# A change to a kernel

A Trainium2 kernel in raw Bass. Each change is traced through the code before it is run; then its result is given, and at the end why.

## The inputs

The reference program's inputs, by name, type and shape:

~~~text
x: float32 [128, 128, 256]
adj: bool [128, 128, 128]
L0_gnn_Wq: float32 [256, 256]
L0_gnn_Wk: float32 [256, 256]
L0_gnn_Wv: float32 [256, 256]
L0_gnn_Wo: float32 [256, 256]
L0_gnn_bo: float32 [256]
L1_gnn_Wq: float32 [256, 256]
L1_gnn_Wk: float32 [256, 256]
L1_gnn_Wv: float32 [256, 256]
L1_gnn_Wo: float32 [256, 256]
L1_gnn_bo: float32 [256]
L2_gnn_Wq: float32 [256, 256]
L2_gnn_Wk: float32 [256, 256]
L2_gnn_Wv: float32 [256, 256]
L2_gnn_Wo: float32 [256, 256]
L2_gnn_bo: float32 [256]
L3_gnn_map_w: float32 [256, 256]
L3_gnn_map_b: float32 [256]
L3_gnn_q_w: float32 [256, 256]
L3_gnn_q_b: float32 [256]
L3_gnn_k_w: float32 [256, 256]
L3_gnn_k_b: float32 [256]
L3_gnn_gcn_map_w: float32 [256, 256]
L3_gnn_gcn_map_b: float32 [256]
L3_gnn_gcn_W: float32 [32, 32]
~~~

## The kernel

This version passes the check below. Parts that the changes do not touch are left out, as marked.

~~~python
from contextlib import ExitStack
import concourse.bass as bass
from concourse import mybir
F32 = mybir.dt.float32
F32R = mybir.dt.float32r
BF16 = mybir.dt.bfloat16
U8 = mybir.dt.uint8
I32 = mybir.dt.int32
ALU = mybir.AluOpType
ACT = mybir.ActivationFunctionType
AX_X = mybir.AxisListType.X
P = 128
STREAMS = 2
GB = 2
MASKED = 2.0 ** 100
LN_EPS = 1e-5
HI, LO = 0, 1
SPLIT_PRODUCTS = [(HI, HI), (HI, LO), (LO, HI)]
def build(nc, x, adj, attn_w, attn_bo, gcn_w, gcn_cols, gcn_tail, out):
    B, N, D = x.shape
    LAYERS = attn_w.shape[0]
    H, DH = 4, 64
    GH, DK = 8, 32
    DC = D // P
    NT = B // (GB * STREAMS)
    GF = GB * D
    THRESHOLD = 0.1
    GSCALE = float(DK) ** -0.5
    NORM2_MIN = 1e-16
    assert N == P and DC == 2 and H * DH == D and GH * DK == D
    WQ, WK, WV, WO = range(4)
    WM, WMQ, WMK, WG = range(4)
    RAW_MT, RAW_M, RAW_QT, RAW_KT = range(4)
    with ExitStack() as ctx:
        def sb(name, shape, dt=F32):
            return ctx.enter_context(nc.sbuf_tensor(name, shape, dt))
        def sem(name):
            return ctx.enter_context(nc.semaphore(name))
        def sems(name):
            return [sem(f"{name}{s}") for s in range(STREAMS)]
# ... lines 41 to 52 left out
        def per_stream(name, shape, dt=F32):
            return [sb(f"{name}{s}", shape, dt) for s in range(STREAMS)]
        stage = per_stream("stage", [P, GB, D])
        y_sum = per_stream("y_sum", [P, GF])
        x_keep = per_stream("x_keep", [P, GF])
        x_new = per_stream("x_new", [P, GF])
        xt = [[sb(f"xt_hi{s}", [P, DC, GB * N], F32R), sb(f"xt_lo{s}", [P, DC, GB * N], F32R)]
              for s in range(STREAMS)]
# ... lines 61 to 63 left out
        kt = per_stream("kt", [P, DC, GB * N])
        v_rows = per_stream("v_rows", [P, GF])
        probs_all = sb("probs_all", [P, STREAMS, GB * H * N])
        probs_t_all = sb("probs_t_all", [P, STREAMS, 2, GB * H * N])
        m_rows = per_stream("m_rows", [P, DC, GB * N])
# ... lines 69 to 71 left out
        mask_add = per_stream("mask_add", [P, GB, N], BF16)
        neg_max = per_stream("neg_max", [P, 8])
        row_sum = per_stream("row_sum", [P, GB, GH])
        gate_sum = per_stream("gate_sum", [P, GB, GH])
        out_t = per_stream("out_t", [P, DC, GB * N])
# ... lines 77 to 83 left out
        RG = 2
        probs = [probs_all[:, s].rearrange("p (b h j) -> p b h j", b=GB, h=H) for s in range(STREAMS)]
        gates_t = [[probs_t_all[:, s, half].rearrange("p (b h i) -> p b h i", b=GB, h=H) for half in range(2)]
                   for s in range(STREAMS)]
        probs_t = [gates_t[s][0] for s in range(STREAMS)]
        flat = {name: [v[s][:].rearrange("p c n -> p (c n)") for s in range(STREAMS)]
                for name, v in (("m", m_rows), ("sq", square), ("q", qt), ("k", kt))}
        psum = [ctx.enter_context(nc.psum_tensor(f"psum{s}", [P, 4, 512], F32)) for s in range(STREAMS)]
        SC0, SC1, WK0, WK1 = range(4)
        x_mid = nc.dram_tensor("x_mid", [B, N, D], F32, kind="Internal").ap()
        FREED, FULL = 1, 2
# ... lines 95 to 113 left out
        max_ready = [sems(f"max{b}_ready") for b in range(GB)]
        exp_ready = [sems(f"exp{b}_ready") for b in range(GB)]
        rcp_ready = [sems(f"rcp{b}_ready") for b in range(GB)]
        probs_ready = [sems(f"probs{b}_ready") for b in range(GB)]
        pt_psum = [sems(f"pt{b}_psum") for b in range(GB)]
        pt_ready = [sems(f"pt{b}_ready") for b in range(GB)]
# ... lines 120 to 133 left out
        g_pair_psum = sems("g_pair_psum")
        gate_ready = [sems(f"gate{b}_ready") for b in range(GB)]
        gt_psum = [sems(f"gt{b}_psum") for b in range(GB)]
        gt_ready = [sems(f"gt{b}_ready") for b in range(GB)]
# ... lines 138 to 142 left out
        ATTN_ITS = LAYERS * NT
        block = ctx.enter_context(nc.Block())
        def graphs(t, s):
            return bass.ds(t * (STREAMS * GB) + s * GB, GB)
        def credit(eng, *families):
            for family in families:
                for one in family:
                    eng.sem_inc(one, 1)
# ... lines 151 to 164 left out
            def store(t, it, s, target):
                sp.wait_ge(x_done[s], it + FULL)
                sp.wait_ge(stored[s], it * 16 + 16)
                sp.dma_start(target[graphs(t, s), :, :].rearrange("b n d -> n b d"),
                             x_new[s][:].rearrange("p (b d) -> p b d", b=GB)).then_inc(stored[s], 16)
            def load_raw(layer):
                if not isinstance(layer, int) or layer > 0:
                    sp.wait_ge(wo_split, layer)
                sp.dma_start(raw_w[:], attn_w[bass.ds(layer, 1)].rearrange("l m (c p) o -> p (l m) c o", p=P)) \
                  .then_inc(raw_loaded, 16)
            def load_bias(layer):
                for s in range(STREAMS):
                    sp.wait_ge(x_keep_ready[s], layer * NT + FREED)
                sp.dma_start(bias_rows[:], attn_bo[bass.ds(layer, 1)].rearrange("l p o -> p (l o)")) \
                  .then_inc(bias_loaded, 16)
            def store_both(layer, t):
                for s in range(STREAMS):
                    store(t, layer * NT + t, s, x_mid)
# ... lines 183 to 198 left out
            def load_graph_weights():
                sp.wait_ge(wo_split, LAYERS)
                sp.dma_start(raw_w[:], gcn_w[0:4].rearrange("m (c p) o -> p m c o", p=P)).then_inc(graph_raw_loaded, 16)
                sp.dma_start(raw_g[:], gcn_w[4].rearrange("(c p) o -> p c o", p=P)).then_inc(graph_raw_loaded, 16)
                sp.dma_start(cols[:], gcn_cols).then_inc(graph_raw_loaded, 16)
                sp.wait_ge(const_ready, 9)
                for r in range(P // DK):
                    sp.dma_start(tail_w[r * DK:(r + 1) * DK, r * DK:(r + 1) * DK], gcn_tail) \
                      .then_inc(graph_raw_loaded, 16)
# ... lines 208 to 212 left out
            def graph_load(t, s):
                sp.wait_ge(xt_psum[s], ATTN_ITS + t + FREED)
                sp.wait_ge(x_keep_ready[s], ATTN_ITS + FREED)
                sp.wait_ge(stored[s], (ATTN_ITS - NT + t) * 16 + 32)
                sp.dma_start(stage[s][:], x_mid[graphs(t, s), :, :].rearrange("b n d -> n b d")).then_inc(loaded[s], 16)
                sp.wait_ge(keep_ready[s], t + FREED)
                sp.wait_ge(mask_ready[s], ATTN_ITS + t + FREED)
                sp.dma_start(mask_words[s][:], adj[graphs(t, s), :, :].rearrange("b i j -> i b j")) \
                  .then_inc(mask_loaded[s], 16)
            def load_keep(t, s):
                sp.wait_ge(y_ready[s], ATTN_ITS + t + FREED)
                sp.dma_start(x_keep[s][:].rearrange("p (b d) -> p b d", b=GB),
                             x_mid[graphs(t, s), :, :].rearrange("b n d -> n b d")).then_inc(kept[s], 16)
# ... lines 226 to 259 left out
            def mask_term(it, s):
                landed, freed = it * 16 + 16, it + FREED
                pool.compute_val(landed)
                pool.compute_val(freed)
                pool.wait_ge(const_ready, 9)
                pool.wait_ge(mask_loaded[s], landed)
                pool.wait_ge(scores_psum[s], freed)
                pool.tensor_scalar(mask_add[s][:], mask_raw[s], -1.0, MASKED, ALU.add, ALU.mult) \
                    .then_inc(mask_ready[s], 1)
            def add_bias(it, s, layer):
                pool.wait_ge(bias_loaded, layer * 16 + 16)
                pool.wait_ge(loaded[s], it * 16 + 16)
                pool.wait_ge(y_ready[s], it + FREED)
                pool.tensor_tensor(x_keep[s][:].rearrange("p (b f) -> p b f", b=GB), stage[s][:],
                                   bias_rows[:].unsqueeze(1).to_broadcast([P, GB, D]), ALU.add) \
                    .then_inc(x_keep_ready[s], 1)
# ... lines 276 to 286 left out
            def attention(before, now, nxt, next_layer):
                for s, other, summed in ((0, 1, before), (1, 0, now)):
                    if nxt is not None:
                        mask_term(nxt, s)
                    if summed is not None:
                        norm_rows(summed, other)
                    if nxt is not None:
                        add_bias(nxt, s, next_layer)
# ... lines 295 to 320 left out
            def graph(now, nxt):
                for s in range(STREAMS):
                    if nxt is not None:
                        graph_masks(nxt, s)
                    if now is not None:
                        norm_rows(ATTN_ITS + now, s)
# ... lines 327 to 331 left out
        def _(pe):
            credit(pe, xt_psum, v_psum, scores_psum, *pt_psum, o_psum, wo_psum, g_pair_psum, *gt_psum)
            credit(pe, q_psum, k_psum, m_psum, ss_psum, g_out_psum, out_rows_psum)
            def split_product(dst, left, right):
                n = len(SPLIT_PRODUCTS) * DC
                for i, (a, b) in enumerate(SPLIT_PRODUCTS):
                    for c in range(DC):
                        k = i * DC + c
                        last = pe.matmul(dst, left[a](c), right[b](c), start=(k == 0), stop=(k == n - 1))
                return last
            def transpose_rows(s, bank, rows):
                for b in range(GB):
                    for c in range(DC):
                        o = c * GB * N + b * N
                        last = pe.transpose(psum[s][:, bank, o:o + N], rows[:, b, c * P:(c + 1) * P], ident[:])
                return last
            def project_t(s, bank, slot):
                for m in range(DC):
                    last = split_product(
                        psum[s][:, bank, m * GB * N:(m + 1) * GB * N],
                        [lambda c, w=w: w[:, slot, c, m * P:(m + 1) * P] for w in w_part],
                        [lambda c, v=v: v[:, c, :] for v in xt[s]])
                return last
            def project_rows(s, bank, left, slot):
                for b in range(GB):
                    last = split_product(
                        psum[s][:, bank, b * D:(b + 1) * D],
                        [lambda c, v=v: v[:, c, b * N:(b + 1) * N] for v in left],
                        [lambda c, w=w: w[:, slot, c, :] for w in w_part])
                return last
            def transpose_x(it, s):
                pe.wait_ge(loaded[s], it * 16 + 16)
                transpose_rows(s, SC1, stage[s]).then_inc(xt_psum[s], 1)
            def project_qk(it, s, layer):
                pe.wait_ge(w_split, layer + 1)
                pe.wait_ge(xt_hi_ready[s], it + FULL)
                pe.wait_ge(xt_lo_ready[s], it + FULL)
                project_t(s, WK1, WQ).then_inc(q_psum[s], 1)
                project_t(s, WK0, WK).then_inc(k_psum[s], 1)
            def project_v(it, s):
                pe.wait_ge(ot_hi_ready[s], it + FREED)
                pe.wait_ge(ot_lo_ready[s], it + FREED)
                project_rows(s, SC0, xt[s], WV).then_inc(v_psum[s], 1)
# ... lines 375 to 392 left out
            def transpose_probs(it, s):
                for b in range(GB):
                    pe.wait_ge(probs_ready[b][s], it + FULL)
                    for h in range(H):
                        last = pe.transpose(psum[s][:, WK0 + b, h * N:(h + 1) * N], probs[s][:, b, h, :], ident[:])
                    last.then_inc(pt_psum[b][s], 1)
            def weighted_values(it, s):
# ... lines 400 to 409 left out
            def project_out(it, s, layer):
                pe.wait_ge(wo_split, layer + 1)
                pe.wait_ge(ot_hi_ready[s], it + FULL)
                pe.wait_ge(ot_lo_ready[s], it + FULL)
                project_rows(s, SC1, ot[s], WO).then_inc(wo_psum[s], 1)
            def attention(now, nxt, layer, next_layer):
                for s, other, ending in ((0, 1, now), (1, 0, nxt)):
                    if nxt is not None:
                        transpose_x(nxt, s)
                    if ending is not None:
                        scores(ending, other)
                    if now is not None:
                        weighted_values(now, s)
                    if nxt is not None:
                        project_qk(nxt, s, next_layer)
                    if now is not None:
                        project_out(now, s, layer)
                    if nxt is not None:
                        project_v(nxt, s)
                    if ending is not None:
                        transpose_probs(ending, other)
# ... lines 431 to 452 left out
            def graph_transpose_x(t, s):
                pe.wait_ge(loaded[s], (ATTN_ITS + t) * 16 + 16)
                transpose_rows(s, 3, stage[s]).then_inc(xt_psum[s], 1)
            def graph_project_m(t, s):
                pe.wait_ge(xt_hi_ready[s], ATTN_ITS + t + FULL)
                pe.wait_ge(xt_lo_ready[s], ATTN_ITS + t + FULL)
                project_t(s, 3, WM).then_inc(m_psum[s], 1)
            def graph_project_q(t, s):
                project_t(s, 0, WMQ).then_inc(q_psum[s], 1)
            def graph_project_k(t, s):
                project_t(s, 1, WMK).then_inc(k_psum[s], 1)
            def square_sums(t, s):
                pe.wait_ge(scaled_ready[s], t + FREED)
                pe.wait_ge(sq_ready[s], t + FULL)
                for c in range(DC):
                    last = pe.matmul(psum[s][:, 2, c * GB * N:(c + 1) * GB * N], head_ones[:], square[s][:, c, :],
                                     start=True, stop=True)
                last.then_inc(ss_psum[s], 1)
            def graph_values(t, s):
                pe.wait_ge(m_ready[s], t + FULL)
                project_rows(s, 3, xt[s], WG).then_inc(v_psum[s], 1)
            def graph_pairs(t, s, half):
                if half == 0:
                    pe.wait_ge(mask_ready[s], ATTN_ITS + t + FULL)
                    pe.wait_ge(q_ready[s], ATTN_ITS + t + FULL)
                    pe.wait_ge(k_ready[s], ATTN_ITS + t + FULL)
                    pe.wait_ge(n_ready[s], t + FULL)
                    pe.wait_ge(v_ready[s], ATTN_ITS + t + FULL)
                else:
                    for p in range(2):
                        pe.wait_ge(gt_ready[p][s], t * 2 + FULL)
                for r in range(4):
                    pe.matmul(psum[s][:, r, 0:GB * N].rearrange("p (b j) -> p b j", b=GB), ident_bf[:], mask_add[s][:],
                              start=True, stop=True)
                for left, right, base in ((qt, kt, 0), (m_rows, m_rows, GB * N)):
                    for b in range(GB):
                        for r in range(4):
                            rows, cols = slice(r * DK, (r + 1) * DK), slice(b * N, (b + 1) * N)
                            last = pe.matmul(psum[s][:, r, base + b * N:base + (b + 1) * N], left[s][rows, half, cols],
                                             right[s][rows, half, cols], start=False, stop=True, skip_group_check=True)
                last.then_inc(g_pair_psum[s], 1)
            def transpose_gates(t, s, half, p):
                pe.wait_ge(gate_ready[p][s], t * 2 + half + FULL)
                for i in range(4):
                    last = pe.transpose(psum[s][:, p, i * N:(i + 1) * N], probs[s][:, p, i, :], ident[:])
                last.then_inc(gt_psum[p][s], 1)
            def gated_values(t, s):
                for p in range(2):
                    pe.wait_ge(gt_ready[p][s], t * 2 + 1 + FULL)
                for half in range(2):
                    for b in range(GB):
                        for r in range(4):
                            p, q = divmod(r, 2)
                            v = b * D + (4 * half + r) * DK
                            o = (half * GB + b) * N
                            last = pe.matmul(psum[s][r * DK:(r + 1) * DK, 2, o:o + N], v_rows[s][:, v:v + DK],
                                             gates_t[s][half][:, p, q * GB + b, :], start=True, stop=True)
                last.then_inc(g_out_psum[s], 1)
            def transpose_out(t, s):
                pe.wait_ge(out_t_ready[s], t + FULL)
                for b in range(GB):
                    for c in range(DC):
                        o = b * D + c * P
                        last = pe.transpose(psum[s][:, 2, o:o + P], out_t[s][:, c, b * N:(b + 1) * N], ident[:])
                last.then_inc(out_rows_psum[s], 1)
            def graph(now, nxt):
                for s, other, ending in ((0, 1, now), (1, 0, nxt)):
                    if now is not None:
                        transpose_gates(now, s, 1, 0)
                        transpose_gates(now, s, 1, 1)
                    if nxt is not None:
                        graph_transpose_x(nxt, s)
                    if now is not None:
                        gated_values(now, s)
                    if nxt is not None:
                        graph_project_m(nxt, s)
                    if now is not None:
                        transpose_out(now, s)
                    if ending is not None:
                        transpose_gates(ending, other, 0, 0)
                    if nxt is not None:
                        graph_project_k(nxt, s)
                    if ending is not None:
                        transpose_gates(ending, other, 0, 1)
                    if nxt is not None:
                        square_sums(nxt, s)
                    if ending is not None:
                        graph_pairs(ending, other, 1)
                    if nxt is not None:
                        graph_project_q(nxt, s)
                        graph_values(nxt, s)
                        graph_pairs(nxt, s, 0)
            pe.wait_ge(const_ready, 9)
            attention(None, 0, 0, 0)
            attention(0, 1, 0, 0)
            with pe.Fori(0, LAYERS - 1) as layer:
                first, after = layer * NT, layer * NT + NT
                with pe.Fori(1, NT - 1) as t:
                    attention(first + t, first + t + 1, layer, layer)
                attention(after - 1, after, layer, layer + 1)
                attention(after, after + 1, layer + 1, layer + 1)
            first = (LAYERS - 1) * NT
            with pe.Fori(1, NT - 1) as t:
                attention(first + t, first + t + 1, LAYERS - 1, LAYERS - 1)
            attention(ATTN_ITS - 1, None, LAYERS - 1, None)
            for s in range(STREAMS):
                pe.wait_ge(y_ready[s], ATTN_ITS + FREED)
            fuse_weights()
            pe.wait_ge(fused_ready, 1)
            graph(None, 0)
            with pe.Fori(0, NT - 1) as t:
                graph(t, t + 1)
            graph(NT - 1, None)
        @block.scalar
        def _(act):
            credit(act, xt_hi_ready, v_ready, *exp_ready, pt_ready[1], ot_hi_ready, log_ready, rstd_ready,
                   m_ready, sq_ready, ss_log_ready, inv_norm_ready, out_t_ready, q_ready, gt_ready[1])
            def split_hi(it, s, bank):
                act.wait_ge(xt_psum[s], it + FULL)
                act.wait_ge(v_psum[s], it + FREED)
                act.activation(xt[s][HI][:].rearrange("p c n -> p (c n)"), psum[s][:, bank, :], ACT.Copy) \
                   .then_inc(xt_hi_ready[s], 1)
            def q_out(it, s):
                act.wait_ge(q_psum[s], it + FULL)
                act.wait_ge(scores_psum[s], it + FREED)
                act.activation(flat["q"][s], psum[s][:, WK1, :], ACT.Copy, scale=float(DH) ** -0.5) \
                   .then_inc(q_ready[s], 1)
            def v_out(it, s):
                act.wait_ge(v_psum[s], it + FULL)
                act.wait_ge(o_psum[s], it + FREED)
                act.activation(v_rows[s][:], psum[s][:, SC0, :], ACT.Copy).then_inc(v_ready[s], 1)
            def exps(it, s, b):
                act.wait_ge(max_ready[b][s], it + FULL)
                act.wait_ge(pt_psum[b][s], it + FREED)
                for h in range(H):
                    last = act.activation(probs[s][:, b, h, :], psum[s][:, SC0 + b, h * N:(h + 1) * N], ACT.Exp,
                                          bias=neg_max[s][:, b * H + h:b * H + h + 1],
                                          accum_out=row_sum[s][:, b, h:h + 1])
                last.then_inc(exp_ready[b][s], 1)
            def pt1(it, s):
                act.wait_ge(pt_psum[1][s], it + FULL)
                act.activation(probs_t[s][:, 1].rearrange("p h i -> p (h i)"), psum[s][:, WK1, :], ACT.Copy) \
                   .then_inc(pt_ready[1][s], 1)
            def ot_hi(it, s):
                act.wait_ge(o_psum[s], it + FULL)
                act.wait_ge(wo_psum[s], it + FREED)
                act.activation(ot[s][HI][:].rearrange("p c n -> p (c n)"), psum[s][:, SC0, :], ACT.Copy) \
                   .then_inc(ot_hi_ready[s], 1)
            def rstd_of(it, s):
                act.wait_ge(mv_ready[s], it + FULL)
                act.activation(log_var[s][:], mean_var[s][:, :, 1], ACT.Ln, bias=eps_col[:, 0:1]) \
                   .then_inc(log_ready[s], 1)
                act.wait_ge(log_ready[s], it + FULL)
                act.activation(rstd[s][:], log_var[s][:], ACT.Exp, scale=-0.5).then_inc(rstd_ready[s], 1)
            def attention(before, now, nxt):
                for s, other, ending, summed in ((0, 1, now, before), (1, 0, nxt, now)):
                    if now is not None:
                        pt1(now, s)
                    if nxt is not None:
                        split_hi(nxt, s, SC1)
                    if ending is not None:
                        exps(ending, other, 0)
                    if now is not None:
                        ot_hi(now, s)
                    if ending is not None:
                        exps(ending, other, 1)
                    if nxt is not None:
                        q_out(nxt, s)
                    if summed is not None:
                        rstd_of(summed, other)
                    if nxt is not None:
                        v_out(nxt, s)
            def m_out(t, s):
                act.wait_ge(m_psum[s], t + FULL)
                act.wait_ge(g_pair_psum[s], t * 2 + FREED)
                for c in range(DC):
                    last = act.activation(m_rows[s][:, c, :], psum[s][:, 3, c * GB * N:(c + 1) * GB * N], ACT.Identity,
                                          bias=cols[:, 0, c:c + 1])
                last.then_inc(m_ready[s], 1)
                act.wait_ge(m_ready[s], t + FULL)
                act.wait_ge(n_ready[s], t + FREED)
                act.activation(flat["sq"][s], flat["m"][s], ACT.Square).then_inc(sq_ready[s], 1)
            def graph_q(t, s):
                act.wait_ge(q_psum[s], ATTN_ITS + t + FULL)
                act.wait_ge(g_pair_psum[s], t * 2 + FREED)
                for c in range(DC):
                    last = act.activation(qt[s][:, c, :], psum[s][:, 0, c * GB * N:(c + 1) * GB * N], ACT.Identity,
                                          bias=fused_b[:, 0, c:c + 1])
                last.then_inc(q_ready[s], 1)
            def graph_k(t, s):
                act.wait_ge(k_psum[s], ATTN_ITS + t + FULL)
                act.wait_ge(g_pair_psum[s], t * 2 + FREED)
                for c in range(DC):
                    last = act.activation(kt[s][:, c, :], psum[s][:, 1, c * GB * N:(c + 1) * GB * N], ACT.Identity,
                                          bias=fused_b[:, 1, c:c + 1])
                last.then_inc(k_ready[s], 1)
            def inverse_norms(t, s):
                act.wait_ge(ss_ready[s], t + FULL)
                act.activation(flat["sq"][s], flat["sq"][s], ACT.Ln).then_inc(ss_log_ready[s], 1)
                act.wait_ge(ss_log_ready[s], t + FULL)
                act.activation(flat["sq"][s], flat["sq"][s], ACT.Exp, scale=-0.5).then_inc(inv_norm_ready[s], 1)
            def graph_exps(t, s, half, p):
                act.wait_ge(max_ready[p][s], ATTN_ITS + t * 2 + half + FULL)
                if half == 0:
                    act.wait_ge(y_ready[s], ATTN_ITS + t + FREED)
                else:
                    act.wait_ge(gt_psum[p][s], t * 2 + half + FREED)
                for q in range(2):
                    for b in range(GB):
                        i, h = q * GB + b, 4 * half + 2 * p + q
                        last = act.activation(probs[s][:, p, i, :], psum[s][:, 2 * p + q, b * N:(b + 1) * N], ACT.Exp,
                                              bias=neg_max[s][:, p * 4 + i:p * 4 + i + 1],
                                              accum_out=row_sum[s][:, b, h:h + 1])
                last.then_inc(exp_ready[p][s], 1)
            def gt1(t, s, half):
                act.wait_ge(gt_psum[1][s], t * 2 + half + FULL)
                act.activation(gates_t[s][half][:, 1].rearrange("p r i -> p (r i)"), psum[s][:, 1, :], ACT.Copy) \
                   .then_inc(gt_ready[1][s], 1)
            def out_copy(t, s):
                act.wait_ge(g_out_psum[s], t + FULL)
                act.wait_ge(out_rows_psum[s], t + FREED)
                act.activation(out_t[s][:].rearrange("p c n -> p (c n)"), psum[s][:, 2, :], ACT.Copy) \
                   .then_inc(out_t_ready[s], 1)
            def graph(now, nxt):
                for s, other, ending in ((0, 1, now), (1, 0, nxt)):
                    if ending is not None:
                        graph_exps(ending, other, 0, 0)
                    if now is not None:
                        gt1(now, s, 1)
                    if nxt is not None:
                        split_hi(ATTN_ITS + nxt, s, 3)
                    if ending is not None:
                        graph_exps(ending, other, 0, 1)
                    if now is not None:
                        out_copy(now, s)
                    if nxt is not None:
                        m_out(nxt, s)
                        graph_k(nxt, s)
                    if ending is not None:
                        gt1(ending, other, 0)
                    if nxt is not None:
                        inverse_norms(nxt, s)
                    if ending is not None:
                        graph_exps(ending, other, 1, 0)
                    if nxt is not None:
                        graph_q(nxt, s)
                    if ending is not None:
                        graph_exps(ending, other, 1, 1)
                    if now is not None:
                        rstd_of(ATTN_ITS + now, s)
            act.preload_act_table_set("natural_log_exp_and_others")
            act.wait_ge(ones_ready, 1)
            attention(None, None, 0)
            attention(None, 0, 1)
            with act.Fori(0, LAYERS - 1) as layer:
                first, after = layer * NT, layer * NT + NT
                with act.Fori(1, NT - 1) as t:
                    attention(first + t - 1, first + t, first + t + 1)
                attention(after - 2, after - 1, after)
                attention(after - 1, after, after + 1)
            first = (LAYERS - 1) * NT
            with act.Fori(1, NT - 1) as t:
                attention(first + t - 1, first + t, first + t + 1)
            attention(ATTN_ITS - 2, ATTN_ITS - 1, None)
            rstd_of(ATTN_ITS - 1, 1)
            act.wait_ge(graph_raw_loaded, 16 * 7)
            graph(None, 0)
            with act.Fori(0, NT - 1) as t:
                graph(t, t + 1)
            graph(NT - 1, None)
        @block.vector
        def _(dve):
            credit(dve, xt_lo_ready, *max_ready, *rcp_ready, *probs_ready, pt_ready[0], ot_lo_ready, y_ready, bn_ready,
                   mv_ready, ss_ready, n_ready, k_ready, *gate_ready, gt_ready[0], scale_step, scaled_ready)
            def split_lo(it, s, bank):
                dve.wait_ge(xt_hi_ready[s], it + FULL)
                dve.tensor_tensor(xt[s][LO][:].rearrange("p c n -> p (c n)"), psum[s][:, bank, :],
                                  xt[s][HI][:].rearrange("p c n -> p (c n)").bitcast(F32), ALU.subtract) \
                   .then_inc(xt_lo_ready[s], 1)
            def k_out(it, s):
                dve.wait_ge(k_psum[s], it + FULL)
                dve.wait_ge(scores_psum[s], it + FREED)
                dve.tensor_copy(flat["k"][s], psum[s][:, WK0, :]).then_inc(k_ready[s], 1)
            def maxima(it, s, b):
                dve.wait_ge(scores_psum[s], it + FULL)
                dve.wait_ge(exp_ready[b][s], it + FREED)
                dve.tensor_reduce(neg_max[s][:, b * H:(b + 1) * H],
                                  psum[s][:, SC0 + b, :].rearrange("p (h j) -> p h j", h=H),
                                  AX_X, ALU.max, negate=True).then_inc(max_ready[b][s], 1)
            def normalise(it, s, b):
                r = rcp[s][:, b * H:(b + 1) * H]
                dve.wait_ge(exp_ready[b][s], it + FULL)
                dve.reciprocal(r, row_sum[s][:, b, 0:H]).then_inc(rcp_ready[b][s], 1)
                dve.wait_ge(rcp_ready[b][s], it + FULL)
                dve.tensor_tensor(probs[s][:, b], probs[s][:, b], r.unsqueeze(2).to_broadcast([P, H, N]), ALU.mult) \
                   .then_inc(probs_ready[b][s], 1)
            def pt0(it, s):
                dve.wait_ge(pt_psum[0][s], it + FULL)
                dve.tensor_copy(probs_t[s][:, 0].rearrange("p h i -> p (h i)"), psum[s][:, WK0, :]) \
                   .then_inc(pt_ready[0][s], 1)
            def ot_lo(it, s):
                dve.wait_ge(ot_hi_ready[s], it + FULL)
                dve.tensor_tensor(ot[s][LO][:].rearrange("p c n -> p (c n)"), psum[s][:, SC0, :],
                                  ot[s][HI][:].rearrange("p c n -> p (c n)").bitcast(F32), ALU.subtract) \
                   .then_inc(ot_lo_ready[s], 1)
            def residual(it, s):
                dve.wait_ge(wo_psum[s], it + FULL)
                dve.wait_ge(x_keep_ready[s], it + FULL)
                dve.wait_ge(x_done[s], it + FREED)
                dve.tensor_tensor(y_sum[s][:], psum[s][:, SC1, :], x_keep[s][:], ALU.add).then_inc(y_ready[s], 1)
            def statistics(it, s):
                dve.wait_ge(y_ready[s], it + FULL)
                for b in range(GB):
                    last = dve.bn_stats(bn[s][:, b, :], y_sum[s][:, b * D:(b + 1) * D])
                last.then_inc(bn_ready[s], 1)
                dve.wait_ge(ones_ready, 1)
                dve.wait_ge(bn_ready[s], it + FULL)
                for b in range(GB):
                    last = dve.bn_aggr(mean_var[s][:, b, :], bn[s][:, b, :])
                last.then_inc(mv_ready[s], 1)
            def attention(before, now, nxt):
                for s, other, ending, summed in ((0, 1, now, before), (1, 0, nxt, now)):
                    if now is not None:
                        pt0(now, s)
                    if nxt is not None:
                        split_lo(nxt, s, SC1)
                    if ending is not None:
                        maxima(ending, other, 0)
                        maxima(ending, other, 1)
                    if summed is not None:
                        statistics(summed, other)
                    if ending is not None:
                        normalise(ending, other, 0)
                    if now is not None:
                        ot_lo(now, s)
                    if ending is not None:
                        normalise(ending, other, 1)
                    if nxt is not None:
                        k_out(nxt, s)
                    if now is not None:
                        residual(now, s)
            def split_weights(slots, count, done):
                hi = w_part[HI][:, slots].rearrange("p m c o -> p (m c o)")
                lo = w_part[LO][:, slots].rearrange("p m c o -> p (m c o)")
                raw = raw_w[:, slots].rearrange("p m c o -> p (m c o)")
                dve.tensor_copy(hi, raw).then_inc(w_hi_ready, 1)
                dve.wait_ge(w_hi_ready, count)
                dve.tensor_tensor(lo, raw, hi.bitcast(F32), ALU.subtract).then_inc(done, 1)
            def split_qkv(layer):
                dve.wait_ge(raw_loaded, layer * 16 + 16)
                for s in range(STREAMS):
                    dve.wait_ge(v_psum[s], layer * NT + FREED)
                split_weights(slice(WQ, WO), layer * 2 + 1, w_split)
            def split_out(layer):
                for s in range(STREAMS):
                    dve.wait_ge(wo_psum[s], layer * NT + FREED)
                split_weights(slice(WO, WO + 1), layer * 2 + 2, wo_split)
            def split_fused():
                bank = psum[0]
                dve.wait_ge(fused_psum, 1)
                flat_w = [w[:].rearrange("p m c o -> p m (c o)") for w in w_part]
                dve.tensor_copy(flat_w[HI][:, WM, :], raw_w[:, RAW_MT].rearrange("p c o -> p (c o)"))
                dve.tensor_scalar(flat_w[HI][:, WMQ, :], bank[:, 0, :], GSCALE, None, ALU.mult)
                dve.tensor_copy(flat_w[HI][:, WMK:WG + 1, :], bank[:, 1:3, :]).then_inc(fused_hi_ready, 1)
                for c in range(DC):
                    dve.tensor_scalar(fused_b[:, 0, c:c + 1], bank[:, 3, c:c + 1], cols[:, 1, c:c + 1], GSCALE,
                                      ALU.add, ALU.mult)
                dve.tensor_tensor(fused_b[:, 1, :], bank[:, 3, DC:2 * DC], cols[:, 2, :], ALU.add)
                dve.tensor_copy(bias_rows[:], bank[:, 3, P:P + D])
                dve.wait_ge(fused_hi_ready, 1)
                dve.tensor_tensor(flat_w[LO][:, WM, :], raw_w[:, RAW_MT].rearrange("p c o -> p (c o)"),
                                  flat_w[HI][:, WM, :].bitcast(F32), ALU.subtract)
                dve.scalar_tensor_tensor(flat_w[LO][:, WMQ, :], bank[:, 0, :], GSCALE,
                                         flat_w[HI][:, WMQ, :].bitcast(F32), ALU.mult, ALU.subtract)
                dve.tensor_tensor(flat_w[LO][:, WMK:WG + 1, :], bank[:, 1:3, :],
                                  flat_w[HI][:, WMK:WG + 1, :].bitcast(F32), ALU.subtract).then_inc(fused_ready, 1)
                dve.wait_ge(fused_ready, 1)
            def norm_guard(t, s):
                dve.wait_ge(ss_psum[s], t + FULL)
                dve.tensor_scalar(flat["sq"][s], psum[s][:, 2, :], NORM2_MIN, None, ALU.max).then_inc(ss_ready[s], 1)
            def normalised(t, s):
                dve.wait_ge(inv_norm_ready[s], t + FULL)
                dve.tensor_tensor(flat["m"][s], flat["m"][s], flat["sq"][s], ALU.mult).then_inc(n_ready[s], 1)
            def graph_v(t, s):
                dve.wait_ge(v_psum[s], ATTN_ITS + t + FULL)
                dve.wait_ge(g_out_psum[s], t + FREED)
                dve.tensor_tensor(v_rows[s][:].rearrange("p (b f) -> p b f", b=GB),
                                  psum[s][:, 3, :].rearrange("p (b f) -> p b f", b=GB),
                                  bias_rows[:].unsqueeze(1).to_broadcast([P, GB, D]), ALU.add).then_inc(v_ready[s], 1)
            def graph_maxima(t, s, half, p):
                dve.wait_ge(g_pair_psum[s], t * 2 + half + FULL)
                dve.wait_ge(exp_ready[p][s], ATTN_ITS + t * 2 + half + FREED)
                dve.tensor_reduce(neg_max[s][:, p * 4:(p + 1) * 4].rearrange("p (q b) -> p q b", q=2),
                                  psum[s][:, 2 * p:2 * p + 2, 0:GB * N].rearrange("p q (b j) -> p q b j", b=GB),
                                  AX_X, ALU.max, negate=True).then_inc(max_ready[p][s], 1)
            def gate(t, s, half, p):
                dve.wait_ge(exp_ready[p][s], ATTN_ITS + t * 2 + half + FULL)
                for q in range(2):
                    for b in range(GB):
                        i, h, o = q * GB + b, 4 * half + 2 * p + q, (GB + b) * N
                        last = dve.scalar_tensor_tensor(probs[s][:, p, i, :], psum[s][:, 2 * p + q, o:o + N], THRESHOLD,
                                                        probs[s][:, p, i, :], ALU.is_gt, ALU.mult,
                                                        accum_out=gate_sum[s][:, b, h:h + 1])
                last.then_inc(gate_ready[p][s], 1)
            def gt0(t, s, half):
                dve.wait_ge(gt_psum[0][s], t * 2 + half + FULL)
                dve.tensor_copy(gates_t[s][half][:, 0].rearrange("p r i -> p (r i)"), psum[s][:, 0, :]) \
                   .then_inc(gt_ready[0][s], 1)
            def output_scale(t, s):
                for b in range(GB):
                    dve.wait_ge(gate_ready[b][s], t * 2 + 1 + FULL)
                dve.tensor_tensor(total[s][:], gate_sum[s][:].rearrange("p b h -> p (b h)"),
                                  row_sum[s][:].rearrange("p b h -> p (b h)"), ALU.add).then_inc(scale_step[s], 1)
                dve.wait_ge(scale_step[s], t * 3 + FULL)
                dve.reciprocal(rcp[s][:], total[s][:]).then_inc(scale_step[s], 1)
                dve.wait_ge(scale_step[s], t * 3 + 1 + FULL)
                dve.wait_ge(keep_ready[s], t + FULL)
                dve.tensor_tensor(total[s][:].rearrange("p (b h) -> p b h", b=GB),
                                  rcp[s][:].rearrange("p (b h) -> p b h", b=GB),
                                  keep[s][:].to_broadcast([P, GB, GH]), ALU.mult).then_inc(scale_step[s], 1)
            def graph_output(t, s):
                scaled = probs_all[:, s, 0:GF]
                dve.wait_ge(scale_step[s], t * 3 + 2 + FULL)
                dve.wait_ge(out_rows_psum[s], t + FULL)
                dve.tensor_tensor(scaled.rearrange("p (h d) -> p h d", d=DK),
                                  psum[s][:, 2, :].rearrange("p (h d) -> p h d", d=DK),
                                  total[s][:].unsqueeze(2).to_broadcast([P, GB * GH, DK]), ALU.mult) \
                   .then_inc(scaled_ready[s], 1)
                dve.wait_ge(scaled_ready[s], t + FULL)
                dve.wait_ge(kept[s], t * 16 + 16)
                dve.wait_ge(x_done[s], ATTN_ITS + t + FREED)
                dve.scalar_tensor_tensor(y_sum[s][:], scaled, 0.0, x_keep[s][:], ALU.max, ALU.add) \
                   .then_inc(y_ready[s], 1)
            def graph(now, nxt):
                for s, other, ending in ((0, 1, now), (1, 0, nxt)):
                    if ending is not None:
                        graph_maxima(ending, other, 0, 0)
                        graph_maxima(ending, other, 0, 1)
                    if now is not None:
                        gt0(now, s, 1)
                    if nxt is not None:
                        split_lo(ATTN_ITS + nxt, s, 3)
                    if ending is not None:
                        gate(ending, other, 0, 0)
                    if now is not None:
                        output_scale(now, s)
                    if ending is not None:
                        gate(ending, other, 0, 1)
                    if now is not None:
                        graph_output(now, s)
                    if ending is not None:
                        gt0(ending, other, 0)
                    if nxt is not None:
                        norm_guard(nxt, s)
                        normalised(nxt, s)
                    if now is not None:
                        statistics(ATTN_ITS + now, s)
                    if ending is not None:
                        graph_maxima(ending, other, 1, 0)
                        graph_maxima(ending, other, 1, 1)
                        gate(ending, other, 1, 0)
                    if nxt is not None:
                        graph_v(nxt, s)
                    if ending is not None:
                        gate(ending, other, 1, 1)
            dve.memset(eps_col[:], LN_EPS).then_inc(ones_ready, 1)
            split_qkv(0)
            split_out(0)
            attention(None, None, 0)
            attention(None, 0, 1)
            with dve.Fori(0, LAYERS - 1) as layer:
                first, after = layer * NT, layer * NT + NT
                with dve.Fori(1, NT - 1) as t:
                    attention(first + t - 1, first + t, first + t + 1)
                split_qkv(layer + 1)
                attention(after - 2, after - 1, after)
                split_out(layer + 1)
                attention(after - 1, after, after + 1)
            first = (LAYERS - 1) * NT
            with dve.Fori(1, NT - 1) as t:
                attention(first + t - 1, first + t, first + t + 1)
            attention(ATTN_ITS - 2, ATTN_ITS - 1, None)
            statistics(ATTN_ITS - 1, 1)
            dve.wait_ge(graph_raw_loaded, 16 * 7)
            for c in range(DC):
                last = dve.tensor_copy(gb_wide[:, c, :], cols[:, 3, c:c + 1].to_broadcast([P, P]))
            last.then_inc(gb_wide_ready, 1)
            for s in range(STREAMS):
                dve.wait_ge(x_keep_ready[s], ATTN_ITS + FREED)
            split_fused()
            graph(None, 0)
            with dve.Fori(0, NT - 1) as t:
                graph(t, t + 1)
            graph(NT - 1, None)
def kernel(x, adj, **w):
    import numpy as np
    import concourse.bacc as bacc
    from concourse.bass_utils import run_bass_kernel_spmd
    def arr(name):
        return np.asarray(w[name])
    x = np.ascontiguousarray(np.asarray(x))
    D = x.shape[2]
    P = 128
    attn = range(3)
    arrays = {
        "x": x,
        "adj": np.ascontiguousarray(np.asarray(adj)).view(np.int32),
        "attn_w": np.stack([np.stack([arr(f"L{l}_gnn_{m}") for m in ("Wq", "Wk", "Wv", "Wo")]) for l in attn]),
        "attn_bo": np.ascontiguousarray(np.broadcast_to(np.stack([arr(f"L{l}_gnn_bo") for l in attn])[:, None], (3, P, D))),
        "gcn_w": np.stack([arr("L3_gnn_map_w").T, arr("L3_gnn_map_w"), arr("L3_gnn_q_w").T, arr("L3_gnn_k_w").T,
                           arr("L3_gnn_gcn_map_w")]),
        "gcn_cols": np.ascontiguousarray(np.stack([arr(f"L3_gnn_{b}") for b in ("map_b", "q_b", "k_b", "gcn_map_b")])
                                         .reshape(4, D // P, P).transpose(2, 0, 1)),
        "gcn_tail": np.ascontiguousarray(arr("L3_gnn_gcn_W").T),
    }
    nc = bacc.Bacc("TRN2", target_bir_lowering=False, num_devices=1)
    args = [nc.dram_tensor(f"in_{n}", a.shape, mybir.dt.from_np(a.dtype), kind="ExternalInput").ap()
            for n, a in arrays.items()]
    out = nc.dram_tensor("out", x.shape, F32, kind="ExternalOutput").ap()
    build(nc, *args, out)
    r = run_bass_kernel_spmd(nc, [{f"in_{n}": a for n, a in arrays.items()}], core_ids=[0])
    return r.results[0]["out"]
~~~

## The check

Each version is built for the chip and then run in the instruction-level simulator with its race detector on. The run must end, and the outputs must be finite and agree with the reference within bounds. A version can fail by a data race, a semaphore race, a deadlock, NaN or inf, wrong values, a read of memory that it has not written, or a refusal by the build. The simulator fills memory that was never written with NaN and refuses most reads of bytes that still belong to an earlier tile.

## Change 1, to the kernel above

~~~diff
--- before.py
+++ after.py
@@ -519,6 +519,9 @@
                 for s, other, ending in ((0, 1, now), (1, 0, nxt)):
                     if now is not None:
                         transpose_gates(now, s, 1, 0)
+                    if ending is not None:
+                        graph_pairs(ending, other, 0)
+                    if now is not None:
                         transpose_gates(now, s, 1, 1)
                     if nxt is not None:
                         graph_transpose_x(nxt, s)
@@ -541,7 +544,6 @@
                     if nxt is not None:
                         graph_project_q(nxt, s)
                         graph_values(nxt, s)
-                        graph_pairs(nxt, s, 0)
             pe.wait_ge(const_ready, 9)
             attention(None, 0, 0, 0)
             attention(0, 1, 0, 0)
@@ -629,6 +631,7 @@
                     last = act.activation(m_rows[s][:, c, :], psum[s][:, 3, c * GB * N:(c + 1) * GB * N], ACT.Identity,
                                           bias=cols[:, 0, c:c + 1])
                 last.then_inc(m_ready[s], 1)
+            def m_square(t, s):
                 act.wait_ge(m_ready[s], t + FULL)
                 act.wait_ge(n_ready[s], t + FREED)
                 act.activation(flat["sq"][s], flat["m"][s], ACT.Square).then_inc(sq_ready[s], 1)
@@ -660,10 +663,9 @@
                 for q in range(2):
                     for b in range(GB):
                         i, h = q * GB + b, 4 * half + 2 * p + q
-                        last = act.activation(probs[s][:, p, i, :], psum[s][:, 2 * p + q, b * N:(b + 1) * N], ACT.Exp,
-                                              bias=neg_max[s][:, p * 4 + i:p * 4 + i + 1],
-                                              accum_out=row_sum[s][:, b, h:h + 1])
-                last.then_inc(exp_ready[p][s], 1)
+                        act.activation(probs[s][:, p, i, :], psum[s][:, 2 * p + q, b * N:(b + 1) * N], ACT.Exp,
+                                       bias=neg_max[s][:, p * 4 + i:p * 4 + i + 1],
+                                       accum_out=row_sum[s][:, b, h:h + 1]).then_inc(exp_ready[p][s], 1)
             def gt1(t, s, half):
                 act.wait_ge(gt_psum[1][s], t * 2 + half + FULL)
                 act.activation(gates_t[s][half][:, 1].rearrange("p r i -> p (r i)"), psum[s][:, 1, :], ACT.Copy) \
@@ -675,31 +677,31 @@
                    .then_inc(out_t_ready[s], 1)
             def graph(now, nxt):
                 for s, other, ending in ((0, 1, now), (1, 0, nxt)):
+                    if now is not None:
+                        graph_exps(now, s, 1, 1)
+                        gt1(now, s, 1)
+                    if nxt is not None:
+                        split_hi(ATTN_ITS + nxt, s, 3)
                     if ending is not None:
                         graph_exps(ending, other, 0, 0)
                     if now is not None:
-                        gt1(now, s, 1)
-                    if nxt is not None:
-                        split_hi(ATTN_ITS + nxt, s, 3)
+                        out_copy(now, s)
                     if ending is not None:
                         graph_exps(ending, other, 0, 1)
-                    if now is not None:
-                        out_copy(now, s)
                     if nxt is not None:
                         m_out(nxt, s)
+                        m_square(nxt, s)
+                    if ending is not None:
+                        gt1(ending, other, 0)
+                    if nxt is not None:
                         graph_k(nxt, s)
-                    if ending is not None:
-                        gt1(ending, other, 0)
-                    if nxt is not None:
                         inverse_norms(nxt, s)
+                    if now is not None:
+                        rstd_of(ATTN_ITS + now, s)
                     if ending is not None:
                         graph_exps(ending, other, 1, 0)
                     if nxt is not None:
                         graph_q(nxt, s)
-                    if ending is not None:
-                        graph_exps(ending, other, 1, 1)
-                    if now is not None:
-                        rstd_of(ATTN_ITS + now, s)
             act.preload_act_table_set("natural_log_exp_and_others")
             act.wait_ge(ones_ready, 1)
             attention(None, None, 0)
@@ -841,15 +843,15 @@
                                   bias_rows[:].unsqueeze(1).to_broadcast([P, GB, D]), ALU.add).then_inc(v_ready[s], 1)
             def graph_maxima(t, s, half, p):
                 dve.wait_ge(g_pair_psum[s], t * 2 + half + FULL)
-                dve.wait_ge(exp_ready[p][s], ATTN_ITS + t * 2 + half + FREED)
+                dve.wait_ge(exp_ready[p][s], ATTN_ITS + (t * 2 + half) * 4 + FREED)
                 dve.tensor_reduce(neg_max[s][:, p * 4:(p + 1) * 4].rearrange("p (q b) -> p q b", q=2),
                                   psum[s][:, 2 * p:2 * p + 2, 0:GB * N].rearrange("p q (b j) -> p q b j", b=GB),
                                   AX_X, ALU.max, negate=True).then_inc(max_ready[p][s], 1)
             def gate(t, s, half, p):
-                dve.wait_ge(exp_ready[p][s], ATTN_ITS + t * 2 + half + FULL)
                 for q in range(2):
                     for b in range(GB):
                         i, h, o = q * GB + b, 4 * half + 2 * p + q, (GB + b) * N
+                        dve.wait_ge(exp_ready[p][s], ATTN_ITS + (t * 2 + half) * 4 + i + FULL)
                         last = dve.scalar_tensor_tensor(probs[s][:, p, i, :], psum[s][:, 2 * p + q, o:o + N], THRESHOLD,
                                                         probs[s][:, p, i, :], ALU.is_gt, ALU.mult,
                                                         accum_out=gate_sum[s][:, b, h:h + 1])
@@ -870,7 +872,7 @@
                 dve.tensor_tensor(total[s][:].rearrange("p (b h) -> p b h", b=GB),
                                   rcp[s][:].rearrange("p (b h) -> p b h", b=GB),
                                   keep[s][:].to_broadcast([P, GB, GH]), ALU.mult).then_inc(scale_step[s], 1)
-            def graph_output(t, s):
+            def output_rows(t, s):
                 scaled = probs_all[:, s, 0:GF]
                 dve.wait_ge(scale_step[s], t * 3 + 2 + FULL)
                 dve.wait_ge(out_rows_psum[s], t + FULL)
@@ -878,6 +880,8 @@
                                   psum[s][:, 2, :].rearrange("p (h d) -> p h d", d=DK),
                                   total[s][:].unsqueeze(2).to_broadcast([P, GB * GH, DK]), ALU.mult) \
                    .then_inc(scaled_ready[s], 1)
+            def output_sum(t, s):
+                scaled = probs_all[:, s, 0:GF]
                 dve.wait_ge(scaled_ready[s], t + FULL)
                 dve.wait_ge(kept[s], t * 16 + 16)
                 dve.wait_ge(x_done[s], ATTN_ITS + t + FREED)
@@ -885,36 +889,40 @@
                    .then_inc(y_ready[s], 1)
             def graph(now, nxt):
                 for s, other, ending in ((0, 1, now), (1, 0, nxt)):
+                    if now is not None:
+                        graph_maxima(now, s, 1, 1)
+                    if ending is not None:
+                        normalised(ending, other)
+                    if now is not None:
+                        gate(now, s, 1, 0)
+                    if ending is not None:
+                        graph_v(ending, other)
+                    if now is not None:
+                        gate(now, s, 1, 1)
+                        gt0(now, s, 1)
                     if ending is not None:
                         graph_maxima(ending, other, 0, 0)
+                    if nxt is not None:
+                        split_lo(ATTN_ITS + nxt, s, 3)
+                    if ending is not None:
                         graph_maxima(ending, other, 0, 1)
-                    if now is not None:
-                        gt0(now, s, 1)
-                    if nxt is not None:
-                        split_lo(ATTN_ITS + nxt, s, 3)
-                    if ending is not None:
                         gate(ending, other, 0, 0)
                     if now is not None:
                         output_scale(now, s)
                     if ending is not None:
                         gate(ending, other, 0, 1)
                     if now is not None:
-                        graph_output(now, s)
+                        output_rows(now, s)
                     if ending is not None:
                         gt0(ending, other, 0)
+                    if now is not None:
+                        output_sum(now, s)
                     if nxt is not None:
                         norm_guard(nxt, s)
-                        normalised(nxt, s)
                     if now is not None:
                         statistics(ATTN_ITS + now, s)
                     if ending is not None:
                         graph_maxima(ending, other, 1, 0)
-                        graph_maxima(ending, other, 1, 1)
-                        gate(ending, other, 1, 0)
-                    if nxt is not None:
-                        graph_v(nxt, s)
-                    if ending is not None:
-                        gate(ending, other, 1, 1)
             dve.memset(eps_col[:], LN_EPS).then_inc(ones_ready, 1)
             split_qkv(0)
             split_out(0)
~~~

### Trace

1. The diff, hunk by hunk.
 - PE `graph`: `graph_pairs(.., 0)` leaves the end of phase `(nxt, s)` and runs as `(ending, other)` one phase later, between the two half-1 `transpose_gates`. It writes all four banks of `psum[other]`.
 - ACT `m_out`: its Square becomes `m_square`.
 - ACT `graph_exps`: `exp_ready[p][s]` rises after each of the four activations instead of once.
 - ACT `graph`: new order; `graph_exps(.., 1, 1)` crosses into the next phase and `rstd_of` moves earlier.
 - DVE `graph_maxima` and `gate`: new `exp_ready` thresholds, the latter waited per `i`.
 - DVE `graph_output` splits into `output_rows` and `output_sum`; `scaled` is defined in both.
 - DVE `graph`: `normalised`, `graph_v`, `graph_maxima(.., 1, 1)` and both half-1 gates cross into the next phase.

2. Are the moved calls complete? In `graph(None, 0)`, phase s=0 has no `ending`. Phase s=1 has `ending=0, other=0`, so PE runs pairs(0, stream 0, 0) and DVE runs `normalised(0, 0)` and `graph_v(0, 0)`. In `graph(0, 1)`, phase s=0 handles (0, stream 1) and phase s=1 handles (1, stream 0). In `graph(NT - 1, None)`, phase 0 handles (NT-1, stream 1) and phase 1 has no `ending`. The deferred half-1 gates use `now`: stream 0 in phase 0, stream 1 in phase 1, the last graph included. Each runs once per graph and stream.

3. `exp_ready` counts. One credit plus ATTN_ITS attention increments gives ATTN_ITS+1 at graph entry. Call n = 2t+half adds four. Maxima for n=0 waits for ATTN_ITS+1, for n=1 ATTN_ITS+5, and for the last, n=2NT-1, ATTN_ITS+8NT-3: all earlier exps each time. Gate i waits for ATTN_ITS+4n+i+2, which is exactly exps 0 to i complete. ACT alone increments, in FIFO order, so the counts agree.

4. PSUM before the moved half-0 pairs. `q_ready` and `k_ready` close banks 0 and 1, `n_ready` follows `norm_guard` on bank 2, and `v_ready` closes bank 3. The wait on `mask_ready` is retained. The matmuls on stream `other` do not touch the banks used by the adjacent gate transposes of stream `s`. Half 1 still waits for both `gt_ready`.

5. Other bank reuse. Bank 3 for the next x is written after `transpose_gates(now, s, 1, 1)` has waited for `gate_ready[1]`, whose last gate has waited for all four exps. Banks 0 and 1 are reused for q and k after `gated_values` has waited for both half-1 `gt_ready`. Bank 2 for square sums waits for `scaled_ready[s] >= t + FREED`. These reuses have waits.

6. SBUF after the splits. `m_square` keeps `m_ready` at t+FULL and `n_ready` at t+FREED. `output_sum` keeps `scaled_ready`, `kept` and `x_done`. `scaled` covers 512 columns, the p=0 half of `probs`; the next half-0 exps wait for `y_ready` at ATTN_ITS+t+FREED, hence for the previous `output_sum`. `total` is read by `output_rows`, and `output_sum` waits for that. For half 1, `gt_psum[p] >= 2t+2` means the half-0 transpose is done before `probs` is overwritten. `output_scale` reads `row_sum` after the last gates, which waited for every exp. `gate_sum` of half 0 is rewritten a whole graph later, past `scale_step`.

7. Does a wait cycle arise? In a middle phase DVE starts with maxima(now,s,1,1), fed by pairs of the previous phase; `normalised` and `graph_v` need ACT and PE work issued in the previous phase. ACT's exps(1,1) then needs only that maximum and the half-0 transpose. The gates release PE's transpose(1,0), pairs(other,0) and transpose(1,1). These feed `gt0`, `gt1`, the maxima and `transpose_x`. `split_hi` and `split_lo` feed project_m, while `gated_values` feeds `out_copy` and `transpose_out`. Next come `output_rows`, the half-0 gate transposes, `gt0` and `gt1`; `m_square` precedes `gt1`, so `square_sums` can finish. `norm_guard` precedes ACT's `inverse_norms`, and `statistics` precedes `rstd_of`. Pairs(other,1) feeds maximum and exps(1,0), and project_q feeds `graph_q`. The printed chain moves forward. `graph_masks`, `load` and `norm_rows` are left out, so their own waits are not judged.

8. Can the finer `exp_ready` leave ACT and DVE in one PSUM bank? ACT reads `psum[s][:, 2 * p + q, b * N:(b + 1) * N]`. With p=0, i=0 is bank 0 columns 0 to 127, i=1 is bank 0 columns 128 to 255, and i=2 and 3 are the same columns of bank 1. DVE reads `psum[s][:, 2 * p + q, o:o + N]`: gate 0 is bank 0 columns 256 to 383, gate 1 bank 0 columns 384 to 511, and gates 2 and 3 the same in bank 1.

9. First trip, n=0. At `exp_ready = ATTN_ITS + 2` exp 0 is complete and gate 0 may start. Exp 1 is next in ACT's queue and waits for nothing on DVE. Gate 0 and exp 1 therefore both read bank 0, all 128 partitions, with no order between them. At ATTN_ITS+4 the same happens with gate 2 and exp 3 in bank 1. For p=1 the banks are 2 and 3. In the middle and last graphs the offsets only grow by 4n, so each call has the pair whenever DVE is already waiting.

10. Do disjoint columns or read-only access excuse it? The Trainium skill's PSUM page says that ScalarE and VectorE touching one bank and quadrant together raises `PSUM_COLLISION`, read against read and disjoint columns included, and that the readers mostly get wrong data. All four quadrants are shared here.

11. Could another wait close it? `max_ready` precedes all the exps, and `gt_psum` or `y_ready` concerns the former contents of `probs`. Gate 0 has no wait for exp 1, and exp 1 has none for gate 0. The removed wait, one increment after the fourth exp, was what kept the engines apart. The neighbouring paths stay ordered: `split_lo` waits for `xt_hi_ready`, maxima precede exps through `max_ready`, and `gt0` and `gt1` use banks 0 and 1 separately.

12. Bytes of `probs` in that overlap: gate 0 rewrites `[:, p, 0, :]` while exp 1 writes `[:, p, 1, :]`, and the accumulator columns differ. So the SBUF side is clean; the conflict is purely at bank level.

13. Weighing. Counts, coverage and the printed wait chain hold. The one fault is the unordered ACT and DVE read of one PSUM bank, first possible at gate 0 against exp 1 in the first graph. The forecast is a PSUM bank conflict; the remaining doubt is whether the race detector counts two reads of disjoint columns.

Verdict before the run: it fails with a data race (chance of passing: 35 in 100).

### Result

The version failed with a data race.

~~~text
PsumBankConflict: PSUM bank conflict (core 0): DVE READ(psum0) and the earlier Activation READ(psum0) both use PSUM bank 0, partitions 0-31, and nothing orders them: the earlier instruction is Activation instruction #2893 and engine DVE is only synchronized with Activation instructions through #2892.
Prior Instruction I-3290 : ACT Activation out=[dt.float32@probs_all_set+128:[[2048, 128], [1, 128]], dt.float32@row_sum0_set+8:[[16, 128], [1, 1]]] in=[dt.float32@psum0_set+128:[[2048, 128], [1, 128]], dt.float32@neg_max0_set+1:[[8, 128], [1, 1]], 1, 0] func=ActivationFunctionType.Exp  update:S[exp0_ready0]++1
Current Instruction I-4101 : DVE TensorScalarPtr wait:S[exp0_ready0]>=98 out=[dt.float32@probs_all_set:[[2048, 128], [1, 128]], dt.float32@gate_sum0_set:[[16, 128], [1, 1]]] in=[dt.float32@psum0_set+256:[[2048, 128], [1, 128]], 0.1, dt.float32@probs_all_set:[[2048, 128], [1, 128]]] op0=AluOpType.is_gt reverse0=False op1=AluOpType.mult reverse1=False apply_transpose=False is_tensor_scalar_addr=False is_scalar_tensor_tensor=True is_tensor_tensor_scan=False negate_second_output=False 
~~~

## Trying a fix

Step 9 found this. `exp0_ready0>=98` gives ATTN_ITS = 96 and n = 0. I-3290, at `psum0_set+128`, is exp 1 (Activation #2893). I-4101, at `psum0_set+256`, is gate 0, ordered only through #2892. Each gate must wait for both exps of its bank.

~~~diff
--- before.py
+++ after.py
@@ -852,5 +852,5 @@
                     for b in range(GB):
                         i, h, o = q * GB + b, 4 * half + 2 * p + q, (GB + b) * N
-                        dve.wait_ge(exp_ready[p][s], ATTN_ITS + (t * 2 + half) * 4 + i + FULL)
+                        dve.wait_ge(exp_ready[p][s], ATTN_ITS + (t * 2 + half) * 4 + (q + 1) * GB - 1 + FULL)
                         last = dve.scalar_tensor_tensor(probs[s][:, p, i, :], psum[s][:, 2 * p + q, o:o + N], THRESHOLD,
                                                         probs[s][:, p, i, :], ALU.is_gt, ALU.mult,
~~~

For q=0 the wait covers exps 0 and 1, the only ones on bank 2p; for q=1 it covers all four. Gates 0 and 1 may still run beside exps 2 and 3, which read bank 2p+1. No count exceeds the four increments of a call, and ACT needs no gate within the call, so no cycle arises. What remains is a second fault in the reordered phases, or in left-out Pool and load code. Chance of passing: 87 in 100.

The patched version passed the check.

The pass confirms that the bank order is enough for the simulator's detector, and that no second fault shows in the reordered phases; the patched version was not run on a chip. The patch cures the fault. It gives up only the overlap of gate 0 with exp 1 and of gate 2 with exp 3; gates 0 and 1 may still run beside exps 2 and 3.

## Why change 1 failed

The deciding rule, in the message and on the Trainium skill's PSUM page, is that order is owed per bank and quadrant, reads and disjoint columns included. Before the change, `gate` waited once, for an increment that came after the fourth exp of the call, so every exp had left both banks before any gate read one.

A chip would be harmed whenever the two reads overlap in time: `PSUM_COLLISION` is raised and the reads mostly return wrong data.

The trace in hindsight. The cause was reached. Steps 8 and 9 decided it, and both hold. Step 13's doubt, "whether the race detector counts two reads of disjoint columns", is settled: it does. Step 7 leaves `graph_masks`, `load` and `norm_rows` unjudged; the pass of the patched version shows that the reordered phases end in the simulator.

To carry over. When a semaphore between two of TensorE, ScalarE and VectorE is made finer than one signal per group, map each increment to the PSUM bank and quadrants that its instruction accesses. Every access of the signalling engine to a bank and quadrant that the other engine uses must either be complete at the increment which that engine waits for, or itself wait until the other engine's access is done. This holds even where both sides only read different columns.
